# A change to a kernel

A Trainium2 kernel in raw Bass. Each change is traced through the code before it is run; then its result is given, and at the end why.

## The inputs

The reference program's inputs, by name, type and shape:

~~~text
x: float32 [4, 256, 256]
fside_BxSxS_0: float32 [4, 256, 256]
cond_512: float32 [4, 64]
L0_cond_w: float32 [256]
L0_cond_u: float32 [256]
L0_ffn_weight1: bfloat16 [704, 256]
L0_ffn_weight2: bfloat16 [704, 256]
L0_ffn_weight3: bfloat16 [256, 704]
L1_cond_w: float32 [256]
L1_cond_u: float32 [256]
L1_ffn_router_w: float32 [256, 8]
L1_ffn_gate_w: float32 [8, 256, 256]
L1_ffn_up_w: float32 [8, 256, 256]
L1_ffn_down_w: float32 [8, 256, 256]
L1_ffn_shared_gate_w: float32 [256, 256]
L1_ffn_shared_up_w: float32 [256, 256]
L1_ffn_shared_down_w: float32 [256, 256]
L2_cond_w: float32 [256]
L2_cond_u: float32 [256]
L2_ffn_w_gate: float32 [1024, 256]
L2_ffn_w_up: float32 [1024, 256]
L2_ffn_w_down: float32 [256, 1024]
L2_ffn_ln_weight: float32 [1024]
L3_cond_w: float32 [256]
L3_cond_u: float32 [256]
L3_ffn_ln1_w: float32 [256]
L3_ffn_ln2_w: float32 [256]
L3_ffn_wq: float32 [256, 2048]
L3_ffn_wk: float32 [256, 2048]
L3_ffn_wv: float32 [256, 2048]
L3_ffn_wo: float32 [2048, 256]
L3_ffn_gate_w: float32 [16, 256]
L3_ffn_eg_w: float32 [16, 176, 256]
L3_ffn_eu_w: float32 [16, 176, 256]
L3_ffn_ed_w: float32 [16, 256, 176]
L3_ffn_sg_w: float32 [352, 256]
L3_ffn_su_w: float32 [352, 256]
L3_ffn_sd_w: float32 [256, 352]
~~~

## The kernel

This version passes the check below. Parts that the changes do not touch are left out, as marked.

~~~python
import math
import struct
from contextlib import ExitStack
import concourse.bass as bass
from concourse import mybir
F32 = mybir.dt.float32
F32R = mybir.dt.float32r
BF16 = mybir.dt.bfloat16
ALU = mybir.AluOpType
ACT = mybir.ActivationFunctionType
AX = mybir.AxisListType
P = 128
# ... lines 13 to 15 left out
W = 512
NCH = KD * T // W
# ... lines 18 to 56 left out
def make_gain(nc, k, sb, sem):
# ... lines 58 to 64 left out
    k.WV = sb("WV", [P, 2, W], F32)
    k.NF, k.NB, k.DF, k.DB = [[sb(f"{n}{i}", [P, W], F32) for i in range(2)] for n in ("NF", "NB", "DF", "DB")]
# ... lines 67 to 74 left out
    k.RC = sb("RC", [P, W], F32)
# ... lines 76 to 80 left out
def chunk(t, j):
    return halves(t)[:, bass.ds(j * W, W)]
# ... lines 83 to 98 left out
def gain_den(pe, k, c, den):
    layer, j = gain_layer(c)
    slot = gain_slot(c)
# ... lines 102 to 105 left out
    pe.matmul(den[:], k.IDF[:], k.DF[slot][:], start=True, stop=False)
    pe.matmul(den[:], k.IDF[:], k.DB[slot][:], start=False, stop=False)
    pe.matmul(den[:], k.IDF[:], chunk(k.EUK[layer][:], j), start=False, stop=True).then_inc(k.g_sum, 1)
def gain_num(pe, k, c, num):
    slot = gain_slot(c)
    pe.wait_ge(k.g_scan, 8 * c + 8)
    pe.wait_ge(k.g_w, c + 1)
    pe.matmul(num[:], k.IDF[:], k.NF[slot][:], start=True, stop=False)
    pe.matmul(num[:], k.IDF[:], k.NB[slot][:], start=False, stop=False)
# ... lines 115 to 123 left out
class GainVector:
    def __init__(self, v, k, c):
        self.v, self.k, self.c, self.slot = v, k, c, gain_slot(c)
# ... lines 127 to 130 left out
    def both_ways(self, of, fw, bw):
        v, k = self.v, self.k
        for s in range(2):
            at = self.j * W + s * SEQ
# ... lines 135 to 139 left out
    def den_scans(self):
# ... lines 141 to 143 left out
        self.both_ways(k.EK, k.DF[self.slot], k.DB[self.slot])
    def num_scans(self):
        self.v.wait_ge(self.k.g_ekv, ORDER.index(self.j) + 1)
        self.both_ways(self.k.EKV, self.k.NF[self.slot], self.k.NB[self.slot])
    def add(self):
        v, k, c, s = self.v, self.k, self.c, self.slot
# ... lines 150 to 159 left out
    def divide(self, den=None, num=None):
        v, k, c, s = self.v, self.k, self.c, self.slot
# ... lines 162 to 218 left out
class Cond:
    def __init__(self, name, sb, sem, residual, SG=None):
        self.SG = sb(f"SG_{name}", [P, 2, W], F32) if SG is None else SG
# ... lines 222 to 226 left out
def layer0(nc, k, io):
# ... lines 228 to 232 left out
    with ExitStack() as ctx:
# ... lines 234 to 251 left out
        WQ = sb("WQ", [P, COLS12 + COLS3], BF16)
        W12, W3 = WQ[:, 0:COLS12], WQ[:, COLS12:]
# ... lines 254 to 273 left out
        S = sb("S0", [P, 2, W], F32)
# ... lines 275 to 279 left out
        H = sb("H0", [P, 4, W], F32)
        names = """ld_w ld_v ld_x ld_c zeroed consts bmax s_out s_in qs qmean d_out d_in scaled step summed mark marked halved thr quant
            turned wt factors small gate_up silu0 hmul down0""".split()
# ... lines 283 to 292 left out
        def _(sp):
            sp.dma_start(W12, io["w12"].rearrange("p t d -> p (t d)")).then_inc(ld_w, 16)
            sp.dma_start(W3, io["w3"].rearrange("p t d -> p (t d)")).then_inc(ld_w, 16)
# ... lines 296 to 397 left out
        def _(v):
# ... lines 399 to 403 left out
            v.tensor_reduce(bm[:, b12:], blocks(W3, BLOCK), AX.X, ALU.max,
# ... lines 405 to 442 left out
            def dequant(part, base):
                at, cols, where = part
                for i, c in enumerate(range(0, cols, W)):
                    w = min(W, cols - c)
# ... lines 447 to 502 left out
            def tokens(half):
                for n in (2 * half, 2 * half + 1):
# ... lines 505 to 507 left out
                for n in (2 * half, 2 * half + 1):
# ... lines 509 to 535 left out
        def _(pe):
            pe.wait_ge(consts, 12)
            def sum_part(part, weight, of, first, last):
                _, cols, where = part
                for b, c in enumerate(range(0, cols, W)):
                    w = min(W, cols - c)
# ... lines 542 to 621 left out
            def up(q):
# ... lines 623 to 629 left out
                for o in range(2):
                    for i, (h, part) in enumerate([(0, XH), (0, XL), (1, XH), (1, XL)]):
                        mm = pe.matmul(banks[2 * (q % 2) + o][:], WT12[:, h, o * FF0 + f0:o * FF0 + f0 + P],
                                       part[:, h, n * W:(n + 1) * W], start=(i == 0), stop=(i == 3))
# ... lines 634 to 661 left out
def gain_pieces():
    for c in range(FIRST_GAIN1, LAYERS * NCH):
        for what in ("den", "num", "add", "divide"):
            yield c, what
# ... lines 666 to 671 left out
def gain_pieces_done(v, k, pieces):
    for c, what in pieces:
# ... lines 674 to 676 left out
        elif what == "num":
            g.num_scans()
        elif what == "add":
# ... lines 680 to 693 left out
def layer1(nc, k, io):
    NT = T // P
    with ExitStack() as ctx:
# ... lines 697 to 730 left out
        SS = sb("SS1", [P, 2, W], F32)
        HS = sb("HS1", [P, 4, W], F32)
# ... lines 733 to 741 left out
        (r_in, ws_in, we_in, zeros, zeroed, made, consts, logits, turned, rt, sc, xtok, hot_sum, pos, scat, xt_turned, xt,
         s_up, s_silu, s_h, up, silu, h, h_turned, hf, down, y, acc_sum) = [sem(n + "_1") for n in """r_in ws_in we_in zeros zeroed made
            consts logits turned route score xtok hot_sum pos scat xt_turned xt s_up s_silu s_h up silu h h_turned hf down y
            acc_sum""".split()]
        (raw_in, absd, wmean, factor, rounded, tern) = [sem(n + "_1") for n in "raw_in absd wmean factor rounded tern".split()]
# ... lines 747 to 933 left out
        def _(pe):
# ... lines 935 to 945 left out
            def shared_up(q):
                f, n = q // 2, q % 2
                for o in range(2):
                    for i in range(KD):
                        at = o * UP1 + i * F1 + f * P
                        mm = pe.matmul(shared_banks[q % 2][o][:], WS[:, at:at + P], k.XC[:, i, n * W:(n + 1) * W],
# ... lines 952 to 1043 left out
def layer2(nc, k, io):
    NT = T // P
    with ExitStack() as ctx:
# ... lines 1047 to 1057 left out
        QT = sb("QT2", [P, 2, KD, W], BF16)
# ... lines 1059 to 1063 left out
        S = sb("S2", [P, 2, W], F32)
# ... lines 1065 to 1078 left out
        (ln_in, made, turn, amx, sx, q32, qb, turnq, qt, gate_up, silu, hid, sq, lnd, hmx, post, root, hr, hq, turnh, ht,
         down, ot, turno) = [sem(n + "_2") for n in """ln_in made turn amx sx q32 qb turnq qt gate_up silu hid sq lnd hmx post
            root hr hq turnh ht down ot turno""".split()]
# ... lines 1082 to 1156 left out
        def _(v):
            cond_vector(v, k, cond, 0, [banks[4 + j] for j in range(NCH)])
            rest = PIECES[FIRST_PIECE2:]
            for n in range(2):
                half = tokens(n)
# ... lines 1162 to 1167 left out
                v.tensor_scalar(AM[:, half], AM[:, half], 1e-5, None, ALU.max).then_inc(sx, 1)
                v.wait_ge(sx, 5 * n + 1)
                v.reciprocal(AR[:, half], AM[:, half]).then_inc(sx, 1)
                v.wait_ge(sx, 5 * n + 2)
                v.tensor_scalar(SX[:, half], AR[:, half], 127.0, None, ALU.mult).then_inc(sx, 1)
# ... lines 1173 to 1178 left out
                v.tensor_scalar(QB[:, half].rearrange("p t d -> p (t d)"), Q32[:, n], ROUND + 127.0, ROUND, ALU.min,
                                ALU.subtract).then_inc(qb, 1)
                v.tensor_scalar(KG[:, half], AM[:, half], KW[:, 0:1], 1.0 / 127.0, ALU.mult, ALU.mult).then_inc(sx, 1)
                v.tensor_scalar(KU[:, half], AM[:, half], KW[:, 1:2], 1.0 / 127.0, ALU.mult, ALU.mult).then_inc(sx, 1)
# ... lines 1183 to 1185 left out
            def hidden(t):
                for nh in range(2):
                    q = 2 * t + nh
                    v.wait_ge(silu, q + 1)
                    v.scalar_tensor_tensor(H[:, t, nh * W:(nh + 1) * W], banks[2 * nh + 1][:], KU[:, t:t + 1],
                                           S[:, nh], ALU.mult, ALU.mult).then_inc(hid, 1)
            def factors(n):
                half = parts[n]
                v.wait_ge(root, n + 1)
                v.reciprocal(rstd[:, half], rt[:, half]).then_inc(post, 1)
                v.wait_ge(post, 6 * n + 1)
                v.wait_ge(hmx, parts[n].stop)
                v.tensor_tensor(m2[:, half], mx[:, half], rstd[:, half], ALU.mult).then_inc(post, 1)
                v.wait_ge(post, 6 * n + 2)
                v.tensor_scalar(m2[:, half], m2[:, half], 1e-5, None, ALU.max).then_inc(post, 1)
                v.wait_ge(post, 6 * n + 3)
                v.reciprocal(m2r[:, half], m2[:, half]).then_inc(post, 1)
                v.wait_ge(post, 6 * n + 4)
                v.scalar_tensor_tensor(s2[:, half], m2r[:, half], 127.0, rstd[:, half], ALU.mult, ALU.mult).then_inc(post, 1)
                v.tensor_scalar(i2[:, half], m2[:, half], KW[:, 2:3], 1.0 / 127.0, ALU.mult, ALU.mult).then_inc(post, 1)
# ... lines 1206 to 1238 left out
        def _(pe):
# ... lines 1240 to 1248 left out
            def turn_back(n):
                pe.wait_ge(qb, n + 1)
                for h in range(KD):
                    for i in range(HALF2):
                        t = n * HALF2 + i
                        mm = pe.transpose(half_banks[4 + 2 * n][:, h * W + i * P:h * W + (i + 1) * P],
                                          QB[:, t, h * P:(h + 1) * P], k.IDB[:])
                mm.then_inc(turnq, 1)
            def gates(t):
                for nh in range(2):
# ... lines 1259 to 1261 left out
                    for o in range(2):
                        for h in range(KD):
                            mm = pe.matmul(banks[2 * nh + o][:], QT[:, t // HALF2, h, (t % HALF2) * P:(t % HALF2 + 1) * P],
                                           WT[:, o, h * FF2 + nh * W:h * FF2 + (nh + 1) * W],
# ... lines 1266 to 1300 left out
                    pe.wait_ge(qt, 2)
                gates(t)
            for u in range(LATE2):
                gates(EARLY2 + u)
                turn_hidden(u)
            for u in range(LATE2):
                product(u)
            for u in range(LATE2, NT + 2):
                if u < NT:
                    turn_hidden(u)
                if LATE2 + 1 <= u <= NT:
                    product(u - 1)
                back(u - 2)
HEADS, HD = 16, 128
GROUPS = HEADS // 2
GCOL = 512
EPS3 = 1e-6
class NormTiles:
    def __init__(self, sb):
        self.XH = sb("XH3", [P, KD, T], F32R)
        self.XL = sb("XL3", [P, KD, T], F32R)
        self.HN = sb("HN3", [P, KD, T], F32)
        self.SQ = sb("SQ3", [P, KD, T], F32)
        self.LN = sb("LN3", [P, 2, KD], F32)
        self.ms, self.rt, self.rstd = [sb(n + "3", [P, T // P], F32) for n in ("ms", "rt", "rstd")]
class Norm:
    def __init__(self, name, sem, k, tiles, col, sum_banks, spread_banks):
        self.k, self.t, self.col, self.sum_banks, self.spread_banks = k, tiles, col, sum_banks, spread_banks
        self.sq, self.sums, self.mean, self.root, self.rec, self.spread, self.xn, self.xh, self.xl = [
            sem(f"{n}_{name}") for n in "sq sums mean root rec spread xn xh xl".split()]
    def squares(self, act, n):
        for j in ORDER[2 * n:2 * n + 2]:
            act.activation(chunk(self.t.SQ[:], j), chunk(self.k.XC[:], j), ACT.Square).then_inc(self.sq, 1)
    def add_up(self, pe, n):
        pe.wait_ge(self.sq, 2 * n + 2)
        for t in range(4):
            at = (4 * n + t) * P
            for h in range(KD):
                mm = pe.matmul(self.sum_banks[n][:, t:t + 1], self.t.SQ[:, h, at:at + P], self.k.ONES[:, 0:1],
                               start=(h == 0), stop=(h == KD - 1))
        mm.then_inc(self.sums, 1)
    def means(self, v, n):
        t = slice(4 * n, 4 * n + 4)
        v.wait_ge(self.sums, n + 1)
        v.tensor_scalar(self.t.ms[:, t], self.sum_banks[n][:, 0:4], 1.0 / D, EPS3, ALU.mult, ALU.add).then_inc(self.mean, 1)
    def roots(self, act, n):
        t = slice(4 * n, 4 * n + 4)
        act.wait_ge(self.mean, n + 1)
        act.activation(self.t.rt[:, t], self.t.ms[:, t], ACT.Sqrt).then_inc(self.root, 1)
    def factors(self, v, n):
        t = slice(4 * n, 4 * n + 4)
        v.wait_ge(self.root, n + 1)
        v.reciprocal(self.t.rstd[:, t], self.t.rt[:, t]).then_inc(self.rec, 1)
    def spread_out(self, pe, n):
        pe.wait_ge(self.rec, n + 1)
        for t in range(4):
            mm = pe.matmul(self.spread_banks[n][:, t * P:(t + 1) * P],
                           self.t.rstd[:, 4 * n + t:4 * n + t + 1].to_broadcast([P, P]), self.k.IDF[:], start=True,
                           stop=True)
        mm.then_inc(self.spread, 1)
    def normalise(self, v, n):
        v.wait_ge(self.spread, n + 1)
        for j in ORDER[2 * n:2 * n + 2]:
            v.scalar_tensor_tensor(chunk(self.t.HN[:], j), chunk(self.k.XC[:], j),
                                   self.t.LN[:, self.col, j // 2:j // 2 + 1], self.spread_banks[n][:], ALU.mult,
                                   ALU.mult).then_inc(self.xn, 1)
    def high(self, act, n):
        for i in (2 * n, 2 * n + 1):
            act.wait_ge(self.xn, i + 1)
            j = ORDER[i]
            act.activation(chunk(self.t.XH[:], j), chunk(self.t.HN[:], j), ACT.Copy).then_inc(self.xh, 1)
    def low(self, v, n):
        for i in (2 * n, 2 * n + 1):
            v.wait_ge(self.xh, i + 1)
            j = ORDER[i]
            v.tensor_tensor(chunk(self.t.XL[:], j), chunk(self.t.HN[:], j), chunk(self.t.XH[:], j).bitcast(F32),
                            ALU.subtract).then_inc(self.xl, 1)
def each_group(eng, body):
    body(0, None, 0)
    for g in range(1, GROUPS):
# ... lines 1381 to 1389 stand in the diff
    return isinstance(g, int) and g == GROUPS - 1
def made(g, n):
    return LAST_MADE[n] if is_last(g) else n
def made_at(g, c):
    return LAST_MADE.index(c) if is_last(g) else c
def unit(g, n):
    return ((n // 2) % 2, 2 * (n // 4) + n % 2) if is_last(g) else (n // 4, n % 4)
def out_chunk(g, n):
    return (n % 2, n // 2) if is_last(g) else (n // 2, n % 2)
def steps_of(g):
    for step in LAST_PLAN if is_last(g) else PLAN:
# ... lines 1401 to 1406 stand in the diff
    with ExitStack() as ctx:
        cond = Cond("l3", lambda n, s, d: ctx.enter_context(nc.sbuf_tensor(n, s, d)),
                    lambda n: ctx.enter_context(nc.semaphore(n)), residual=True)
        k.clear()
        block = ctx.enter_context(nc.Block())
        @block.scalar
        def _(act):
            cond_scalar(act, k, cond)
        @block.vector
        def _(v):
            cond_vector(v, k, cond, 1, [k.banks[4 + j] for j in range(NCH)])
EXPERTS3, INTER, TOP3 = 16, 176, 6
PAIRS3 = 1 + EXPERTS3 // 2
HEAD3, TAIL3 = 64, INTER - 128
TAILS3 = 2 * PAIRS3 * TAIL3
UNITS3 = PAIRS3 + -(-TAILS3 // (2 * P))
GC3 = KD * 2 * P
def chunks_of(i):
    if i < PAIRS3:
        return [P, P]
    return [min(P, TAILS3 - at) for at in (2 * P * (i - PAIRS3), 2 * P * (i - PAIRS3) + P) if at < TAILS3]
def pieces(c):
    at, end = c * P, min((c + 1) * P, TAILS3)
    while at < end:
        which, lo = divmod(at, TAIL3)
        n = min(TAIL3 - lo, end - at)
        yield at - c * P, n, which // 2, which % 2, lo
        at += n
STEPS3 = [(i, f, n, rows) for i in range(UNITS3) for f, rows in enumerate(chunks_of(i)) for n in range(2)]
STEPS3[1], STEPS3[2] = STEPS3[2], STEPS3[1]
FIRST3 = [min(q for q, x in enumerate(STEPS3) if x[0] == i) for i in range(UNITS3)] + [len(STEPS3)]
def weights_of(i, f):
    return i if i < PAIRS3 else PAIRS3 + 2 * (i - PAIRS3) + f
SETS3 = PAIRS3 + -(-TAILS3 // P)
SET_STEPS3 = [[q for q, (i, f, n, rows) in enumerate(STEPS3) if weights_of(i, f) == w] for w in range(SETS3)]
ROUTE3, OWN3 = 2, (10, 12, 14, 16)
class Packed:
    TWS = 3
    def __init__(self, nc, k, sb, sem, weights, routed_d, X, W3, split_before, out_before):
        self.k, self.weights, self.routed_d, self.X = k, weights, routed_d, X
        self.RAW, self.WH, self.WL = W3
        self.split_before, self.out_before = split_before, out_before
        self.TW = sb("TW_l4", [P, self.TWS, T], F32)
        self.S = sb("S_l4", [P, 2, W], F32)
        self.B = sb("B_l4", [P, 2, W], F32)
        self.H = sb("H_l4", [P, 2, W], F32)
        self.raw_in = [sem(f"raw_in{n}_l4") for n in range(2)]
        self.tw_in = [sem(f"tw_in{n}_l4") for n in range(self.TWS)]
        self.raw_count, self.tw_count = {}, {}
        self.tw_one, self.w_high, self.w_low, self.gate_up, self.silu, self.upped, self.hidden, self.h_high, \
            self.h_low, self.down = [sem(n + "_l4") for n in
                                     "tw_one w_high w_low gate_up silu upped hidden h_high h_low down".split()]
        raw, tw = [0, 0], [0] * self.TWS
        for i in range(UNITS3):
            n = 2 if i < PAIRS3 else 2 * sum(len(list(pieces(2 * (i - PAIRS3) + f))) for f in range(len(chunks_of(i))))
            raw[i % 2] += 16 * n
            self.raw_count[i] = raw[i % 2]
        for w in range(1, SETS3):
            tw[w % self.TWS] += 16 * (2 if w < PAIRS3 else len(list(pieces(w - PAIRS3))))
            self.tw_count[w] = tw[w % self.TWS]
    def load_raw(self, sp, i):
        slot = i % 2
        if i >= 2:
            sp.wait_ge(self.w_low, 3 * (i - 1))
        else:
            sp.wait_ge(self.split_before[0], self.split_before[1][i])
        up = self.RAW[:, slot, 0:2 * GC3].rearrange("p (o r) -> p o r", r=2 * P)
        if i < PAIRS3:
            sp.dma_start(up, self.weights[i][:, 0:4 * 3 * P].rearrange("p (o r) -> p o r", r=3 * P)[:, :, 0:2 * P]
                         ).then_inc(self.raw_in[slot], 16)
            sp.dma_start(self.RAW[:, slot, 2 * GC3:3 * GC3], self.weights[i][:, 12 * P:12 * P + 2 * D]).then_inc(
                self.raw_in[slot], 16)
            return
        for f in range(len(chunks_of(i))):
            for at, n, pair, which, lo in pieces(2 * (i - PAIRS3) + f):
                r = 2 * P + which * HEAD3 + lo
                sp.dma_start(up[:, :, f * P + at:f * P + at + n],
                             self.weights[pair][:, 0:4 * 3 * P].rearrange("p (o r) -> p o r", r=3 * P)[:, :, r:r + n]
                             ).then_inc(self.raw_in[slot], 16)
                r = which * HEAD3 + lo
                sp.dma_start(self.RAW[at:at + n, slot, 2 * GC3 + f * D:2 * GC3 + (f + 1) * D],
                             self.weights[pair][r:r + n, 12 * P + 2 * D:]).then_inc(self.raw_in[slot], 16)
    def load_tw(self, sp, w):
        slot = w % self.TWS
# ... lines 1491 to 1496 left out
        for at, n, pair, which in parts:
            row = 2 * (pair - 1) + which if pair else EXPERTS3
            sp.dma_start(self.TW[at:at + n, slot], self.routed_d[row:row + 1].to_broadcast([n, T])).then_inc(
                self.tw_in[slot], 16)
# ... lines 1501 to 1520 left out
    def up_pair(self, pe, q):
# ... lines 1522 to 1528 left out
        for o in range(2):
            passes = [(h, w, x) for h in range(KD) for w, x in ((self.WH, high), (self.WH, low), (self.WL, high))]
            for s, (h, w, x) in enumerate(passes):
                at = o * GC3 + (h * 2 + f) * P
                mm = pe.matmul(self.k.banks[2 * (q % 2) + o][0:rows], w[:, i % 2, at:at + rows],
                               x[:, h, n * W:(n + 1) * W], start=(s == 0), stop=(s == len(passes) - 1))
# ... lines 1535 to 1567 left out
    def weigh(self, v, q):
# ... lines 1569 to 1577 left out
        v.tensor_tensor(self.B[0:rows, q % 2], self.k.banks[2 * (q % 2) + 1][0:rows],
                        self.TW[0:rows, w % self.TWS, n * W:(n + 1) * W], ALU.mult).then_inc(self.upped, 1)
# ... lines 1580 to 1611 left out
def layer3(nc, k, io):
    scale = float(HD) ** -0.5
    with ExitStack() as ctx:
# ... lines 1615 to 1649 left out
        (ln_in, mask, w_high, w_low, proj, evac0, evac1, scores, rowmax, negmax, expd, recd, normed, turned,
         pt, av, ah, al, wo, added) = [sem(n + "_3") for n in """ln_in mask w_high w_low proj evac0 evac1 scores
            rowmax negmax expd recd normed turned pt av ah al wo added""".split()]
        r_in, logits, rt, ex_, cw_turned, rows, sent, owned, summed, stored = [
            sem(n + "_4") for n in ("r_in", "logits", "route", "exps", "turned", "rows", "sent", "owned", "summed", "stored")]
        ex = Packed(nc, k, sb, sem, io["l3_experts"], routed_d, (XH, XL), (RAW, WH, WL),
                    (w_low, [4 * (GROUPS - 1), 4 * GROUPS]), (wo, [4 * (GROUPS - 1), 4 * GROUPS]))
        with nc.sbuf_tensor("Q3", [P, 2, T], F32) as Q, nc.sbuf_tensor("K3", [P, 2, T], F32) as K:
            pass
        ex.HH, ex.HL = sb("HH_l4", [P, 4, W], F32R), sb("HL_l4", [P, 4, W], F32R)
        evac = (evac0, evac1)
        def target(c):
            if c < 4 or c >= 8:
                head, c2 = (0, c) if c < 4 else (1, c - 8)
                return (Q if c2 < 2 else K)[:, head, (c2 % 2) * W:(c2 % 2 + 1) * W]
            return V[:, 2 * (c - 4):2 * (c - 4) + 2].rearrange("p t d -> p (t d)")
        def evacuate(eng, g, n, do):
            c = made(g, n)
            eng.wait_ge(proj, 12 * g + n + 1)
            if later(g):
                if c < 4:
                    eng.wait_ge(scores, 8 * (g - 1) + 4)
                elif c < 8:
# ... lines 1673 to 1675 left out
            do(target(c), banks[n % 2][:]).then_inc(evac[n % 2], 1)
        block = ctx.enter_context(nc.Block())
        @block.sync
        def _(sp):
# ... lines 1680 to 1694 left out
            for n, j in enumerate(ORDER):
                sp.wait_ge(summed, n + 1)
                sp.dma_start(io["out"][:, j * W:(j + 1) * W], chunk(k.X[:], j)).then_inc(stored, 16)
            sp.wait_ge(stored, 16 * NCH)
        def split_low(pool, g, slot):
            for m in range(4):
                pool.wait_ge(w_high, 4 * g + (m + 1))
                c = slice(m * GCOL, (m + 1) * GCOL)
                pool.tensor_tensor(WL[:, slot, c], RAW[:, slot, c], WH[:, slot, c].bitcast(F32),
                                   ALU.subtract).then_inc(w_low, 1)
        @block.gpsimd
        def _(pool):
# ... lines 1707 to 1712 left out
            def body(g, u, r):
                if not is_last(g):
# ... lines 1715 to 1719 left out
        def split_high(act, g, count, slot, m):
            act.wait_ge(raw_in[slot], 16 * count)
            if not isinstance(g, int) or g >= 2:
                act.wait_ge(wo, 4 * (g - 1))
            c = slice(m * GCOL, (m + 1) * GCOL)
            act.activation(WH[:, slot, c], RAW[:, slot, c], ACT.Copy).then_inc(w_high, 1)
        @block.scalar
        def _(act):
# ... lines 1728 to 1738 left out
            def body(g, u, r):
                for kind, n, at in steps_of(g):
                    s = n % 2
                    if kind == "C":
                        evacuated(at, n)
                    if kind == "C" and is_last(g) and n in (4, 6, 8):
                        ex.split_high(act, 0, n // 2 - 2)
                    if kind == "C" and n in (4, 6, 8, 10) and not is_last(g):
                        split_high(act, g + 1, 1 if u is None else r + 2, 1 if u is None else u, n // 2 - 2)
                    if kind == "S":
# ... lines 1749 to 1753 left out
                    if kind == "T":
                        q = 8 * g + n
                        act.wait_ge(turned, q + 1)
                        if later(g) or n >= 2:
                            act.wait_ge(av, q - 1)
                        act.activation(PT[:, s], banks[4 + s][:, 0:3 * P], ACT.Copy).then_inc(pt, 1)
                    if kind == "A":
                        q = 8 * g + n
                        act.wait_ge(av, q + 1)
                        if later(g):
                            act.wait_ge(wo, 4 * g)
                        head, b = unit(g, n)
                        act.activation(AH[:, head, b * SEQ:(b + 1) * SEQ], banks[6 + s][:, 0:SEQ],
                                       ACT.Copy).then_inc(ah, 1)
                    if kind == "Q":
                        act.wait_ge(added, 4 * g + 2)
                        normb.squares(act, 0)
                    if kind == "R":
                        normb.roots(act, 0)
                    if kind == "X":
                        act.wait_ge(proj, 12 * GROUPS)
                        normb.high(act, 0)
            for n in range(4):
                evacuated(0, n)
            each_group(act, body)
            act.wait_ge(added, 4 * GROUPS)
            normb.squares(act, 1)
            normb.roots(act, 1)
            normb.high(act, 1)
            act.wait_ge(scores, 8 * GROUPS)
            def ahead(q):
                if q == ROUTE3:
                    act.wait_ge(rt, 2)
                    act.activation(PR[:], LG[:], ACT.Exp).then_inc(ex_, 1)
                if q == ROUTE3 + 2:
                    for n in range(2):
                        act.wait_ge(cw_turned, n + 1)
                        act.activation(ROWW[:, n * W:(n + 1) * W], banks[n][0:EXPERTS3], ACT.Copy).then_inc(rows, 1)
            ex.scalar(act, ahead)
        @block.vector
        def _(v):
            v.wait_ge(ln_in, 16)
            for n in range(2):
                norm.means(v, n)
                norm.factors(v, n)
            for n in range(2):
                norm.normalise(v, n)
                norm.low(v, n)
            v.wait_ge(mask, 2)
            def evacuated(g, n):
                if n % 2 == 1:
                    evacuate(v, g, n, lambda out, in_: v.tensor_copy(out, in_))
            def body(g, u, r):
                for kind, n, to in steps_of(g):
                    s = n % 2
                    q = 8 * g + n
                    free = later(g) or n >= 2
                    if kind == "C":
                        evacuated(to, n)
                    if kind == "S":
                        v.wait_ge(scores, q + 1)
                        if free:
                            v.wait_ge(normed, 2 * (q - 1))
                        for i, (a, b) in enumerate(((0, P), (P, 3 * P))):
                            v.tensor_tensor_reduce(EX[:, s, a:b], banks[2 + s][:, a:b], MASK[:, 2 * P - (b - a):],
                                                   1.0, NEG, ALU.add, ALU.max,
                                                   accum_out=mx[:, s, i:i + 1]).then_inc(rowmax, 1)
                        v.wait_ge(rowmax, 2 * (q + 1))
                        v.tensor_scalar(nm[:, s], mx[:, s], -scale, None, ALU.mult).then_inc(negmax, 1)
                    if kind == "N":
                        v.wait_ge(expd, 2 * (q + 1))
                        v.reciprocal(rr[:, s], rs[:, s]).then_inc(recd, 1)
                        v.wait_ge(recd, q + 1)
                        if free:
                            v.wait_ge(turned, q - 1)
                        for i, (a, b) in enumerate(((0, P), (P, 3 * P))):
                            v.tensor_scalar(PN[:, s, a:b], EX[:, s, a:b], rr[:, s, i:i + 1], None,
                                            ALU.mult).then_inc(normed, 1)
                    if kind == "A":
                        v.wait_ge(ah, q + 1)
                        head, b = unit(g, n)
# ... lines 1835 to 1844 stand in the diff
                    if kind == "R":
                        normb.factors(v, 0)
                    if kind == "X":
                        v.wait_ge(proj, 12 * GROUPS)
                        normb.normalise(v, 0)
                        normb.low(v, 0)
            for n in range(4):
                evacuated(0, n)
            each_group(v, body)
            normb.means(v, 1)
            normb.factors(v, 1)
            normb.normalise(v, 1)
            normb.low(v, 1)
            def each(t):
                return t.rearrange("p (t o) -> p t o", o=1).to_broadcast([P, NT, EXPERTS3])
            def routed():
                lg = banks[6][:, 0:NT * EXPERTS3].rearrange("p (t e) -> p t e", e=EXPERTS3)
                v.wait_ge(logits, 1)
                v.tensor_reduce(neg[:], lg, AX.X, ALU.max).then_inc(rt, 1)
                v.wait_ge(rt, 1)
                v.tensor_tensor(LG[:], lg, each(neg[:]), ALU.subtract).then_inc(rt, 1)
                v.wait_ge(ex_, 1)
                v.tensor_reduce(tot[:], PR[:], AX.X, ALU.add).then_inc(rt, 1)
                v.wait_ge(rt, 3)
                v.reciprocal(tot[:], tot[:]).then_inc(rt, 1)
                v.wait_ge(rt, 4)
                v.tensor_tensor(PR[:], PR[:], each(tot[:]), ALU.mult).then_inc(rt, 1)
                v.wait_ge(rt, 5)
                for t in range(NT):
                    v.max(TOP[:, t], PR[:, t]).then_inc(rt, 1)
                v.wait_ge(rt, 5 + NT)
                v.memset(TOP[:, :, TOP3:], -1.0).then_inc(rt, 1)
                v.wait_ge(rt, 6 + NT)
                for t in range(NT):
                    v.match_replace(REP[:, t], TOP[:, t], PR[:, t], -1.0).then_inc(rt, 1)
                v.wait_ge(rt, 6 + 2 * NT)
                v.scalar_tensor_tensor(CW[:], REP[:], 0.0, PR[:], ALU.is_lt, ALU.mult).then_inc(rt, 1)
                v.wait_ge(rt, 7 + 2 * NT)
                v.tensor_reduce(tot[:], CW[:], AX.X, ALU.add).then_inc(rt, 1)
                v.wait_ge(rt, 8 + 2 * NT)
                v.reciprocal(tot[:], tot[:]).then_inc(rt, 1)
                v.wait_ge(rt, 9 + 2 * NT)
                v.tensor_tensor(CW[:], CW[:], each(tot[:]), ALU.mult).then_inc(rt, 1)
            def own(n):
                j = ORDER[n]
                v.tensor_tensor(chunk(k.X[:], j), chunk(k.X[:], j), chunk(k.XC[:], j), ALU.add).then_inc(owned, 1)
            for q in range(len(STEPS3)):
                if q == ROUTE3:
                    ex.product(v, q - 1)
                    routed()
                ex.weigh(v, q)
                if q >= 1 and q != ROUTE3:
                    ex.product(v, q - 1)
                if q in OWN3:
                    own(OWN3.index(q))
            ex.product(v, len(STEPS3) - 1)
            v.wait_ge(owned, NCH)
            for n, j in enumerate(ORDER):
                v.wait_ge(ex.down, len(STEPS3) - 1 + n // 2)
                v.tensor_tensor(chunk(k.X[:], j), chunk(k.X[:], j), banks[4 + j][:], ALU.add).then_inc(summed, 1)
        @block.tensor
        def _(pe):
            for n in range(2):
                norm.add_up(pe, n)
            for n in range(2):
                norm.spread_out(pe, n)
            def project(g, slot, n):
                s = n % 2
                c = made(g, n)
                if n == 0:
                    pe.wait_ge(w_low, 4 * (g + 1))
                if not later(g) and n < 2:
                    pe.wait_ge(norm.xl, 2 * (n + 1))
                if n in (4, 5) and later(g):
                    pe.wait_ge(added, 4 * g - 5 + n)
                elif n >= 2 or later(g):
                    pe.wait_ge(evac[s], 6 * g + n // 2)
                if 4 <= c < 8:
                    for t in (2 * (c - 4), 2 * (c - 4) + 1):
                        passes = [(h, x, w) for h in range(KD) for x, w in ((XH, WH), (XL, WH), (XH, WL))]
                        for i, (h, x, w) in enumerate(passes):
                            at = 2 * GCOL + h * 2 * HD
                            mm = pe.matmul(banks[s][:, (t % 2) * 2 * HD:(t % 2 + 1) * 2 * HD],
                                           x[:, h, t * P:(t + 1) * P], w[:, slot, at:at + 2 * HD],
                                           start=(i == 0), stop=(i == len(passes) - 1))
                else:
                    head, c2 = (0, c) if c < 4 else (1, c - 8)
                    half = c2 % 2
                    passes = [(h, x, w) for h in range(KD) for x, w in ((XH, WH), (XL, WH), (XH, WL))]
                    for i, (h, x, w) in enumerate(passes):
                        at = (c2 // 2) * GCOL + (h * 2 + head) * HD
                        mm = pe.matmul(banks[s][:], w[:, slot, at:at + HD], x[:, h, half * W:(half + 1) * W],
                                       start=(i == 0), stop=(i == len(passes) - 1))
                mm.then_inc(proj, 1)
            def output(g, slot, n, heads):
                m, half = out_chunk(g, n)
                for head in heads:
                    for i, (w, x) in enumerate(((WH, AH), (WH, AL), (WL, AH))):
                        at = 3 * GCOL + head * D + m * P
                        mm = pe.matmul(banks[n % 2][:], w[:, slot, at:at + P], x[:, head, half * W:(half + 1) * W],
                                       start=(head == 0 and i == 0), stop=(head == 1 and i == 2))
                return mm
            def body(g, u, r):
                slot = 0 if u is None else (1 + u) % 2
                for kind, n, to in steps_of(g):
                    s = n % 2
                    q = 8 * g + n
                    free = later(g) or n >= 2
                    if kind == "C":
                        project(to, slot if n >= 4 else 1 - slot, n)
                    if kind == "S":
                        head, b = unit(g, n)
                        for c in (8 * head + b // 2, 8 * head + 2 + b // 2):
                            at = made_at(g, c)
                            pe.wait_ge(evac[at % 2], 6 * g + at // 2 + 1)
                        if free:
                            pe.wait_ge(rowmax, 2 * (q - 1))
                        at = b * SEQ
                        out = banks[2 + s]
                        pe.matmul(out[:, 0:P], Q[:, head, at:at + P], K[:, head, at:at + P], start=True, stop=True)
                        pe.matmul(out[:, P:3 * P], Q[:, head, at + P:at + SEQ], K[:, head, at:at + SEQ],
                                  start=True, stop=True).then_inc(scores, 1)
                    if kind == "T":
                        pe.wait_ge(normed, 2 * (q + 1))
                        if free:
                            pe.wait_ge(pt, q - 1)
                        for i in range(3):
                            mm = pe.transpose(banks[4 + s][:, i * P:(i + 1) * P], PN[:, s, i * P:(i + 1) * P], k.IDF[:])
                        mm.then_inc(turned, 1)
                    if kind == "A":
                        head, b = unit(g, n)
                        pe.wait_ge(pt, q + 1)
                        at = made_at(g, 4 + b)
                        pe.wait_ge(evac[at % 2], 6 * g + at // 2 + 1)
                        if free:
                            pe.wait_ge(al, q - 1)
                        out = banks[6 + s]
                        pe.matmul(out[:, 0:SEQ], V[:, 2 * b, head * HD:(head + 1) * HD], PT[:, s, 0:SEQ],
# ... lines 1983 to 1993 stand in the diff
                        else:
# ... lines 1995 to 2006 stand in the diff
                    if kind == "X":
                        normb.spread_out(pe, 0)
            for n in range(4):
                project(0, 0, n)
            each_group(pe, body)
            pe.wait_ge(added, 4 * GROUPS)
            pe.wait_ge(normb.xl, 2)
            def ahead(q):
                if q == ROUTE3:
                    pe.wait_ge(normb.xl, 4)
                if q == ROUTE3 + 2:
                    pe.wait_ge(rt, 10 + 2 * NT)
                    pe.wait_ge(ex.silu, q - 1)
                    pe.wait_ge(ex.upped, q - 1)
                    for t in range(NT):
                        mm = pe.transpose(banks[t // 4][0:EXPERTS3, (t % 4) * P:(t % 4 + 1) * P], CW[:, t], k.IDF[:])
                        if t % 4 == 3:
                            mm.then_inc(cw_turned, 1)
                    pe.wait_ge(rows, 2)
            def behind(q):
                if q == 0:
                    normb.add_up(pe, 1)
                if q == 1:
                    normb.spread_out(pe, 1)
                    pe.wait_ge(r_in, 16)
                    for t in range(NT):
                        if t % 4 == 0:
                            pe.wait_ge(normb.xn, 2 * (t // 4 + 1))
                        for h in range(KD):
                            mm = pe.matmul(banks[6][:, t * EXPERTS3:(t + 1) * EXPERTS3], HN[:, h, t * P:(t + 1) * P],
                                           RW[:, h], start=(h == 0), stop=(h == KD - 1))
                    mm.then_inc(logits, 1)
                if q == 2:
                    pe.wait_ge(normb.xn, 4)
                    pe.wait_ge(rt, 2)
            ex.tensor(pe, ahead, behind)
def build(nc, io):
    with ExitStack() as kept:
        k = Kit(nc)
        make_kept(nc, k, lambda name, shape, dt: kept.enter_context(nc.sbuf_tensor(name, shape, dt)))
        k.banks = [kept.enter_context(nc.psum_tensor(f"bank{i}", [P, W], F32)) for i in range(8)]
        with ExitStack() as ctx:
            make_gain(nc, k, lambda name, shape, dt: ctx.enter_context(nc.sbuf_tensor(name, shape, dt)),
                      lambda name: ctx.enter_context(nc.semaphore(name)))
            layer0(nc, k, io)
            make_ternary(nc, k, lambda name, shape, dt: ctx.enter_context(nc.sbuf_tensor(name, shape, dt)))
            layer1(nc, k, io)
            layer2(nc, k, io)
            layer3_cond(nc, k)
        layer3(nc, k, io)
def kernel(**inputs):
    import numpy as np
    import concourse.bacc as bacc
    from concourse.bass_utils import run_bass_kernel_spmd
    a = {name: np.asarray(x) for name, x in inputs.items()}
    def features(x):
        x = x.reshape(-1, x.shape[-1]).T
        return x.reshape(-1, P, x.shape[-1]).transpose(1, 0, 2)
    def rows(x):
        return x.reshape(-1, P, x.shape[-1]).transpose(1, 0, 2)
    def flat(x):
        return x.reshape(P, -1)
    def vector(x):
        return x.reshape(-1, P).T
    host = {
        "x": features(a["x"]),
        "side": features(a["fside_BxSxS_0"]),
        "cond": a["cond_512"].reshape(1, -1),
        "wu": np.stack([np.stack([vector(a[f"L{l}_cond_{n}"]) for n in "wu"], 1) for l in range(LAYERS)], 1),
        "w12": rows(np.concatenate([a["L0_ffn_weight1"], a["L0_ffn_weight2"]])),
        "w3": rows(a["L0_ffn_weight3"]),
    }
    host["l1_experts"] = np.stack([
        np.concatenate([flat(rows(g)), flat(rows(u)), flat(rows(d))], 1)
        for g, u, d in [(a["L1_ffn_shared_gate_w"], a["L1_ffn_shared_up_w"], a["L1_ffn_shared_down_w"])]
        + list(zip(a["L1_ffn_gate_w"], a["L1_ffn_up_w"], a["L1_ffn_down_w"]))])
    host["l1_router"] = rows(a["L1_ffn_router_w"])
    host["l2_w"] = np.stack([flat(features(a["L2_ffn_w_gate"])), flat(features(a["L2_ffn_w_up"])),
                             flat(features(a["L2_ffn_w_down"]))], 1)
    host["l2_ln"] = a["L2_ffn_ln_weight"].reshape(1, -1)
# ... lines 2087 to 2109 left out
    io = {name: nc.dram_tensor(name, x.shape, mybir.dt.from_np(x.dtype), kind="ExternalInput").ap()
          for name, x in host.items()}
    io["out"] = nc.dram_tensor("out", (P, KD * T), F32, kind="ExternalOutput").ap()
# ... lines 2113 to 2116 left out
~~~

## The check

Each version is built for the chip and then run in the instruction-level simulator with its race detector on. The run must end, and the outputs must be finite and agree with the reference within bounds. A version can fail by a data race, a semaphore race, a deadlock, NaN or inf, wrong values, a read of memory that it has not written, or a refusal by the build. The simulator fills memory that was never written with NaN and refuses most reads of bytes that still belong to an earlier tile. The race detector takes semaphore waits and drains, with what follows from them, as order. Queue order serves between TensorE's matmuls and transposes, except in the row-tile case below; on another engine it does not order a compute instruction's write after an earlier compute instruction's read, whatever the distance. It also counts as data races, when nothing orders them, two engines on one PSUM bank and 32-partition quadrant, reads included; two matmuls from different row tiles of one tiling mode into one bank and quadrant; and two Pool instructions in which different Q7 cores both read or both write the same 16 partitions, the cores being counted from each operand's start partition. A wait on an engine's compute instruction covers its earlier compute instructions. Most reads of SBUF or PSUM bytes last written under another tensor's name are refused, padding included.

## Change 1, to the kernel above

~~~diff
--- before.py
+++ after.py
@@ -1381,9 +1381,9 @@
         body(g, (g - 1) % 2, (g - 1) // 2)
 def later(g):
     return not isinstance(g, int) or g >= 1
-PLAN = """S0 C4 S1 N0 C5 C6 N1 T0 C7 S2 C8 T1 A0 N2 S3 C9 A1 T2 N3 C10 A2 T3 C11 A3
-    S4 D0 S5 N4 D1 S6 N5 T4 D2 S7 N6 T5 A4 D3 N7 T6 A5 P0 T7 A6 P1 A7 W0 W1 W2 W3""".split()
-LAST_PLAN = """S0 C4 S1 N0 C5 C6 N1 T0 C7 T1 S2 A0 C8 S3 N2 A1 C9 N3 T2 C10 T3 A2 C11 A3
+PLAN = """S0 O0 S1 O1 N0 O2 S2 N1 O3 C4 S3 C5 T0 C6 T1 N2 C7 N3 A0 C8 T2 C9 C10 A1 A2 T3
+    S4 S5 C11 N4 N5 A3 D0 S6 T4 S7 D1 N6 T5 N7 D2 A4 T6 A5 T7 D3 A6 A7""".split()
+LAST_PLAN = """S0 O0 S1 O1 N0 O2 N1 O3 C4 C5 C6 T0 C7 T1 S2 A0 C8 S3 N2 A1 C9 N3 T2 C10 T3 A2 C11 A3
     S4 W0 S5 W1 N4 Q0 S6 N5 T4 M0 S7 N6 T5 A4 N7 T6 A5 R0 T7 A6 X0 A7 W2 W3""".split()
 LAST_MADE = [0, 1, 2, 3, 4, 5, 8, 10, 6, 7, 9, 11]
 def is_last(g):
@@ -1401,6 +1401,9 @@
         kind, n = step[0], int(step[1:])
         if kind == "D":
             yield "C", n, g + 1
+        elif kind == "O":
+            if later(g):
+                yield "O", n, g - 1
         else:
             yield kind, n, g
 def layer3_cond(nc, k):
@@ -1835,10 +1838,10 @@
                         at = (head, slice(b * SEQ, (b + 1) * SEQ))
                         v.tensor_tensor(AL[:, at[0], at[1]], banks[6 + s][:, 0:SEQ], AH[:, at[0], at[1]].bitcast(F32),
                                         ALU.subtract).then_inc(al, 1)
-                    if kind == "W":
-                        m, half = out_chunk(g, n)
+                    if kind in "OW":
+                        m, half = out_chunk(to, n)
                         j = 2 * m + half
-                        v.wait_ge(wo, 4 * g + n + 1)
+                        v.wait_ge(wo, 4 * to + n + 1)
                         v.tensor_tensor(chunk(k.XC[:], j), chunk(k.XC[:], j), banks[n % 2][:], ALU.add).then_inc(added, 1)
                     if kind == "M":
                         normb.means(v, 0)
@@ -1983,11 +1986,15 @@
                                   start=True, stop=False)
                         pe.matmul(out[:, P:SEQ], V[:, 2 * b + 1, head * HD:(head + 1) * HD], PT[:, s, SEQ:3 * P],
                                   start=False, stop=True).then_inc(av, 1)
-                    if kind == "P":
-                        pe.wait_ge(al, 8 * g + 4)
-                        pe.wait_ge(evac[s], 6 * g + 8)
-                        output(g, slot, n, (0,))
-                    if kind == "W" and is_last(g):
+                    if kind == "O":
+                        if n == 0:
+                            pe.wait_ge(al, 8 * to + 8)
+                        if n < 2:
+                            pe.wait_ge(evac[s], 6 * g + 2)
+                        else:
+                            pe.wait_ge(added, 4 * to + n - 1)
+                        output(to, 1 - slot, n, (0, 1)).then_inc(wo, 1)
+                    if kind == "W":
                         if n < 2:
                             pe.wait_ge(al, 8 * g + 4)
                             pe.wait_ge(evac[s], 6 * g + 6)
@@ -1995,12 +2002,6 @@
                             pe.wait_ge(al, 8 * g + 8)
                             pe.wait_ge(normb.xn, 2)
                         output(g, slot, n, (0, 1)).then_inc(wo, 1)
-                    elif kind == "W":
-                        if n == 0:
-                            pe.wait_ge(al, 8 * g + 8)
-                        if n >= 2:
-                            pe.wait_ge(added, 4 * g + n - 1)
-                        output(g, slot, n, (1,) if n < 2 else (0, 1)).then_inc(wo, 1)
                     if kind == "M":
                         pe.wait_ge(added, 4 * g + 2)
                         normb.add_up(pe, 0)
~~~

### Trace

1. The diff, hunk by hunk.
- Hunk 1: `PLAN` loses P0, P1 and W0..W3, gains O0..O3 at its head, and reorders S, N, T, A, C and D. `LAST_PLAN` gains O0..O3 ahead of C4.
- Hunk 2: `steps_of` yields `"O", n, g - 1` when `later(g)`.
- Hunk 3: VectorE adds `banks[n % 2]` into `XC` for kinds O and W, indexed by `to`; semaphores `wo`, `added`.
- Hunk 4: TensorE drops P and gains O, which waits on `al`, `evac[s]`, `added`, reads `WH`/`WL` slot `1 - slot` and `AH`/`AL`, writes banks 0 and 1, and increments `wo`.
- Hunk 5: the W branch for groups before the last goes, with its waits on `al` and `added`.

2. What `g` is. `each_group` prints `body(0, None, 0)` and `body(g, (g - 1) % 2, (g - 1) // 2)` under `range(1, GROUPS)`, so g runs 0..7 as an int. TensorE's slot is 0 for g = 0 and `(1 + u) % 2` after: g = 1 gives 1, g = 2 gives 0. So slot = g % 2, and `1 - slot` is the slot of group g - 1, which O needs.

3. Totals of `wo` and `added`. O runs for to = 0..6, four each, 28; W in group 7 gives four more, 32 = `4 * GROUPS`. VectorE's `v.wait_ge(wo, 4 * to + n + 1)` gives 1..4 in group 1 and 25..28 in group 7, then W0 waits 29. The totals agree, but the increments for group g - 1 now come at the head of group g.

4. Banks 0 and 1 around O. Each group has 12 evacuations, six per parity. O0 waits `evac[0] >= 6g + 2`; for g = 1 that is 8: six of group 0 plus n = 0 and n = 2 of group 1 (D0, D2). That frees bank 0, and O1 does the same with `evac[1]` for D1, D3. O2 waits `added >= 4 * to + 1`, the add after O0. O3 waits `4 * to + 2`, the add after O1. C4 in `project` waits `added >= 4g - 1` (3 for g = 1, the add after O2) and C5 waits `4g` (after O3). The previous add into the same `XC` chunk is covered: TensorE's C5 wait on `added` precedes the next O, whose `wo` VectorE waits for. The banks are ordered.

5. Can O0 get `AH`/`AL`? It waits `al >= 8 * to + 8`, VectorE's A7 of the group before, which waited on `ah` for ScalarE's last copy. On the write side ScalarE's A has `act.wait_ge(wo, 4 * g)`; for g = 1 that is 4, the O3 of group 1. O3 stands before A0 in both plans, so the wait is met and orders the overwrite after the reads. VectorE's `AL` write follows through `ah`.

6. The weight slot. `split_high` for g + 1 writes `WH` slot (g + 1) % 2, the slot O reads in group g. It waits `wo >= 4 * (g - 1)` with its own g, so 4g in the caller's terms: for caller g = 1, `wo >= 4`, again O3. It is issued at C4, C6, C8, C10, after O3 in the plan. `split_low` waits on `w_high`, so the `WL` write follows too. `Packed` uses `(wo, [28, 32])`, and 28 is O3 of group 7, ahead of C4 there. The wait in the `sp` block is left out.

7. Do the waits of S, N and T still point backward in the new order? `PLAN` now runs S0, S1, N0, S2, N1, ..., S3, C5, T0, C6, T1, N2. Group 0, VectorE: S0 and S1 are not `free`. N0 gives `normed` 2. S2 waits `normed >= 2 * (2 - 1) = 2`, met. N1 gives 4; S3 waits `normed >= 4`, met. TensorE: S2 waits `rowmax >= 2`, S3 waits `rowmax >= 4`, from VectorE's S0 and S1. T0 waits `normed >= 2`, T1 waits 4. N2 waits `turned >= 1`, N3 `turned >= 2`; T0 and T1 are ahead of them. ScalarE's S lines are left out.

8. T2 and A0, A1. TensorE's A0 waits `pt >= 1` and `evac[0] >= 3` (C4). T2 waits `normed >= 6` and `pt >= 1`, met. ScalarE's T2 waits `act.wait_ge(av, q - 1)` = 1, from TensorE's A0, which precedes. A1 waits `pt >= 2`. A2 waits `pt >= 3`, `evac[0] >= 4` (C6) and `al >= 1`. T3 on ScalarE waits `av >= 2` (A1), met. No cycle so far.

9. S4, S5, C11. S4 is head 1, b = 0: c = 8 and 10, `evac[0] >= 5` and `>= 6`, from C8 and C10, both earlier. It waits `rowmax >= 6`. S5 has b = 1, b // 2 = 0, the same chunks, and `rowmax >= 8`. VectorE's S4 waits `normed >= 6`, S5 `normed >= 8` (N3), met. S6 needs c = 9 and 11; C11 precedes S6.

10. N4 and N5 against T. The order is T3, S4, S5, C11, N4, N5, A3, D0, S6, T4. N4 waits `turned >= 3` (T2), N5 waits `turned >= 4` (T3); both met. `PN` slot 0 is written by N4 after T2 read it and is read by T4 before N6, which waits `turned >= 5`. S6 on VectorE waits `normed >= 10` (N4), S7 waits 12 (N5). T4 waits `pt >= 3`; ScalarE's T4 waits `av >= 3`. N7 waits `turned >= 6` (T5, just before it).

11. The tail: N7, D2, A4, T6, A5, T7, D3, A6, A7. ScalarE's T5 waits `av >= 4` (A3), T6 waits 5 (A4), T7 waits 6 (A5), each earlier in the list. A6 waits `al >= 5`, A7 `al >= 6`. D0 waits `w_low >= 4 * (g + 2)`, whose last part comes from C10's `split_high`, earlier.

12. D evacuations over `Q` and `K` head 0. `evacuate` waits `scores >= 8 * (g - 1) + 4` with g the next group, which is S3, the last reader of head 0. For `V` (C4..C7) and head 1 (C8..C11) the waits are left out; the printed lines cover them anyway. C4 waits on `added`, and the `proj` increment comes after the previous group's A7 and S7 in TensorE order. The Trainium skill, "TensorE: Matmul & The Clock Gate", states that matmuls end in program order.

13. Across the group edge. S0 of group 1: TensorE waits `evac[0] >= 7` and `>= 8` (D0, D2) and `rowmax >= 14`. S1 uses the same chunks. S2 needs D1, D3: `evac[1] >= 8`. VectorE's N0 (q = 8) waits `turned >= 7` (T6). T0 on ScalarE waits `av >= 7`. VectorE's O0 add waits only on TensorE's O0, whose `al` and `evac` waits are all from the previous group.

14. The last group. `out_chunk(to, n)` with to = 6 is the plain layout on both engines. C4 waits `added >= 27`, C5 28. C6 waits `evac[0] >= 45` (C4). W0 waits `evac[0] >= 48`, all evacuations. Q0 waits `added >= 30`, after W1. W2's lines are partly left out and unchanged. W0's add into chunk 0 follows O0's add (`added` 25), covered through C5's wait on 28 and `wo` 29.

15. Weighing. Every printed wait refers to a step that stands earlier in the common plan, so no cycle shows, and the counts of `wo`, `added`, `evac` agree. The riskiest new access is O reading `WH` slot `1 - slot` and `AH` while ScalarE prepares the next contents; `act.wait_ge(wo, 4 * (g - 1))` in `split_high` and `act.wait_ge(wo, 4 * g)` in A close it. The unseen waits in ScalarE's S step, the GpSimd body and the `sp` block leave some doubt. The forecast is a pass.

Verdict before the run: it passes the check (chance of passing: 80 in 100).

### Result

The version passed the check.

## Why change 1 passed

A near version deadlocked:

~~~text
DeadlockException: Deadlock detected!
simulate(): machine quiescent with 21 timeline(s) still parked — deadlock:
  core 0 I-3321: parked on SemWait { wait: SyncWait { sync_type: semaphore, id: 157, ant_name: Some("rows_4"), wait_mode: sem_ge_imm, wait_value: Some(2), wait_reg: None }, receive_overhead_ns: 0 }
  core 0 I-3525: parked on SemWait { wait: SyncWait { sync_type: semaphore, id: 168, ant_name: Some("w_high_l4"), wait_mode: sem_ge_imm, wait_value: Some(1), wait_reg: None }, receive_overhead_ns: 35 }
[cut]
~~~

From that version to this one:

~~~diff
--- before.py
+++ after.py
@@ -1384,5 +1384,5 @@
 PLAN = """S0 O0 S1 O1 N0 O2 S2 N1 O3 C4 S3 C5 T0 C6 T1 N2 C7 N3 A0 C8 T2 C9 C10 A1 A2 T3
     S4 S5 C11 N4 N5 A3 D0 S6 T4 S7 D1 N6 T5 N7 D2 A4 T6 A5 T7 D3 A6 A7""".split()
-LAST_PLAN = """S0 O0 S1 O1 N0 O2 S2 O3 C4 C5 C6 N1 T0 C7 T1 A0 C8 S3 N2 A1 C9 N3 T2 C10 T3 A2 C11 A3
+LAST_PLAN = """S0 O0 S1 O1 N0 O2 N1 O3 C4 C5 C6 T0 C7 T1 S2 A0 C8 S3 N2 A1 C9 N3 T2 C10 T3 A2 C11 A3
     S4 W0 S5 W1 N4 Q0 S6 N5 T4 M0 S7 N6 T5 A4 N7 T6 A5 R0 T7 A6 X0 A7 W2 W3""".split()
 LAST_MADE = [0, 1, 2, 3, 4, 5, 8, 10, 6, 7, 9, 11]
~~~

The tightest spot is an S step of the last group, where `LAST_MADE` reorders the projections. TensorE's S waits `pe.wait_ge(evac[at % 2], 6 * g + at // 2 + 1)` with `at = made_at(g, c)`, and the C step that feeds this count stands in TensorE's own queue. The rule comes from the code: every C that an S needs must come before it in the plan.

For g = 7, `unit(7, 2)` is head 1, b = 0, so c = 8 and 10, and `made_at` gives 6 and 7. S2 waits `evac[0] >= 46` and `evac[1] >= 46`, the evacuations of C6 and C7. This version has `C6 T0 C7 T1 S2`, so both matmul groups are issued first.

The near version had `O2 S2 O3 C4 C5 C6`. There `evac[0]` can reach only 44 (D0, D2), and TensorE parks on S2 ahead of the C4 and C6 that would raise it. The message is cut and does not show that wait. The `w_high_l4` wait for 1 likely hangs behind it: `ex.split_high(act, 0, ...)` is issued at C4, after an `evacuate` that needs `proj`. The `rows_4` wait lies later still, since ScalarE raises `rows` only after the last group. The one printed wait on it, `pe.wait_ge(rows, 2)`, stands behind S2 in TensorE's queue, so the wait in the message likely belongs to left-out lines of another engine. Such a cycle would likely hang a chip too (not run).

The trace in hindsight. Steps 3 to 6 carried the new O work, but the nearest risk went unchecked: step 14 never ran the last group's S waits through `unit` and `made_at` (S2 needs 46 on both `evac` counters, from C6 and C7), so step 15's claim about every printed wait was untested there.

Step 14 is false in "`evac[0] >= 48`, all evacuations": 48 is the six even steps of eight groups; W1 waits `evac[1] >= 48` for the odd ones.

Step 14 is also false in calling W2's lines partly left out: the listing prints the `else:` and the diff prints its waits, `al >= 64` and `normb.xn >= 2`. Steps 6, 7 and 12 met left-out lines. The pass settles, for the simulator only, the doubts on ScalarE's S step, the GpSimd body and the `sp` block.

To carry over. When a step moves in a plan string shared by several engines, resolve its waits with that plan's own index maps (`unit`, `made_at`), and check that every step on the waiting engine's own queue that a count depends on is issued before the wait.
